# A change to a kernel

A Trainium2 kernel in raw Bass. Each change is traced through the code before it is run; then its result is given, and at the end why.

## The inputs

The reference program's inputs, by name, type and shape:

~~~text
x: float32 [8, 256, 128]
itok_B_0_7: int32 [8]
itok_B_0_3: int32 [8]
L0_cond_wi: float32 [512, 128]
L0_cond_wo: float32 [128, 512]
L0_cond_common_wi_a: float32 [16, 128]
L0_cond_common_wi_b: float32 [512, 16]
L0_cond_common_wo_a: float32 [16, 512]
L0_cond_common_wo_b: float32 [128, 16]
L0_cond_experts_wi_a: float32 [8, 16, 128]
L0_cond_experts_wi_b: float32 [8, 512, 16]
L0_cond_experts_wo_a: float32 [8, 16, 512]
L0_cond_experts_wo_b: float32 [8, 128, 16]
L0_ffn_Wg: float32 [4, 128, 4]
L0_ffn_bg: float32 [4, 4]
L0_ffn_W1: float32 [4, 128, 512]
L0_ffn_b1: float32 [4, 512]
L0_ffn_W2: float32 [4, 512, 128]
L0_ffn_b2: float32 [4, 128]
L1_cond_lora_A: float32 [4, 16, 128]
L1_cond_lora_B: float32 [4, 128, 16]
L1_cond_lang_embed: float32 [4, 128]
L1_ffn_w1_w: float32 [512, 128]
L1_ffn_w1_s: float32 [512]
L1_ffn_w2_w: float32 [512, 128]
L1_ffn_w2_s: float32 [512]
L1_ffn_h1_w: float32 [512, 512]
L1_ffn_h1_s: float32 [512]
L1_ffn_h2_w: float32 [512, 512]
L1_ffn_h2_s: float32 [512]
L1_ffn_w3_w: float32 [128, 512]
L1_ffn_w3_s: float32 [128]
~~~

## The kernel

This version passes the check below. Parts that the changes do not touch are left out, as marked.

~~~python
from contextlib import ExitStack
import concourse.bass as bass
from concourse import mybir
ACT = mybir.ActivationFunctionType
ALU = mybir.AluOpType
AX_X = mybir.AxisListType.X
F32 = mybir.dt.float32
F32R = mybir.dt.float32r
I32 = mybir.dt.int32
P = 128
BATCHES, SEQ, D = 8, 256, 128
TOKENS = BATCHES * SEQ
CHUNK = 512
CHUNKS = TOKENS // CHUNK
PER_CHUNK = CHUNK // SEQ
F = 512
FC = F // P
RANK = 16
LORA_EXPERTS, LANGS = 8, 4
COND_ALPHA = 2.0
EXPERTS, ROUNDS = 4, 4
STEPS = CHUNKS * EXPERTS
BLOCKS = CHUNK // P
EARLY = 6
AHEAD = 4
LORA_W = D + F + F + D
MOE_AT = {0: [0], 1: [1], 2: [2], 3: [3], 4: [4], 5: [5], 6: [6, 7]}
FFN_PIECES = 3 + 2 * FC
WARM = 11
RING = 6
MOE_PIECES = 2 * EXPERTS * F // F
V_B1, V_B2, V_S1, V_S2, V_H1, V_H2, V_S3, V_WG = 0, 16, 20, 24, 28, 32, 36, 37
V_N = V_WG + ROUNDS * EXPERTS
MERGES = 2 * BATCHES + 2
Y_COND = BATCHES
Y_MOE = Y_COND + ROUNDS * STEPS
ADD0 = 2
ADD_MOE = ADD0 + ROUNDS * STEPS
LO_MOE = 2 * ROUNDS * STEPS
Z_ALL = 2 * CHUNKS
GATE_OPS = 11
GATED, H1, H2, W3, PROJECT, MIXTURE = range(6)
FFN_UNITS = ([(GATED, 0, 0), (GATED, 0, 1), (MIXTURE, CHUNKS - 1, 0), (GATED, 0, 2), (GATED, 0, 3)]
             + [(GATED, c, f) for c in range(1, CHUNKS - 1) for f in range(FC)]
             + [(PROJECT, CHUNKS - 1, 0), (H1, 0, 0), (H1, 0, 1), (GATED, CHUNKS - 1, 0), (GATED, CHUNKS - 1, 1),
                (H1, 0, 2), (GATED, CHUNKS - 1, 2), (GATED, CHUNKS - 1, 3), (H1, 0, 3)]
             + [(H1, c, o) for c in range(1, CHUNKS) for o in range(FC)]
             + [(H2, 0, o) for o in range(FC)]
             + [u for c in range(1, CHUNKS) for u in [(H2, c, o) for o in range(FC)] + [(W3, c - 1, 0)]]
             + [(W3, CHUNKS - 1, 0)])
FFN_STAGES = ([(GATED, c) for c in range(CHUNKS - 1)] + [(PROJECT, CHUNKS - 1), (GATED, CHUNKS - 1)]
              + [(H1, c) for c in range(CHUNKS)] + [(H2, 0)]
              + [u for c in range(1, CHUNKS) for u in [(H2, c), (W3, c - 1)]] + [(W3, CHUNKS - 1)])
SLOTS = 5
def hidden_at(kind, c):
    return CHUNKS * kind + c
def wide_at(kind, c):
    return CHUNKS * (kind - H1) + c
def adaln_ffn(nc, x_t, batch_ids, cond_base, lora_all, lang_lora, lang_embed,
              moe_w, vecs, gate_bias, ffn_w, out_t):
    ctx = ExitStack()
    with ctx:
        def sb(name, shape, dt):
            return ctx.enter_context(nc.sbuf_tensor(name, shape, dt))
        def sem(name):
            return ctx.enter_context(nc.semaphore(name))
# ... lines 67 to 69 left out
        xlo = sb("xlo", [P, CHUNKS, CHUNK], F32R)
        moe_hi = sb("moe_hi", [P, 2, EXPERTS * F], F32R)
        moe_lo = sb("moe_lo", [P, 2, EXPERTS * F], F32R)
        ffn_hi = sb("ffn_hi", [P, FFN_PIECES, F], F32R)
        ffn_lo = sb("ffn_lo", [P, FFN_PIECES, F], F32R)
        lang_hi = sb("lang_hi", [P, BATCHES, D], F32R)
        lang_lo = sb("lang_lo", [P, BATCHES, D], F32R)
        hid_hi = sb("hid_hi", [P, 3, FC, CHUNK], F32R)
        hid_lo = sb("hid_lo", [P, 3, FC, CHUNK], F32R)
        act_out = sb("act_out", [P, 2, 2, CHUNK], F32)
        cw_all = sb("cw_all", [P, 2, EXPERTS, CHUNK], F32)
        prod = sb("prod", [P, 2, CHUNK], F32)
        stage = sb("stage", [P, RING * F], F32)
# ... lines 83 to 86 left out
        emb = sb("emb", [P, BATCHES], F32)
        gbias = sb("gbias", [P, ROUNDS * EXPERTS], F32)
        ids = sb("ids", [1, 2 * BATCHES], I32)
        ident = sb("ident", [P, P], F32)
# ... lines 91 to 96 left out
        wins = sb("wins", [P, BLOCKS, EXPERTS], F32)
        chosen = sb("chosen", [P, BLOCKS, EXPERTS], F32)
        top = sb("top", [P, BLOCKS], F32)
        below = sb("below", [P, BLOCKS, EXPERTS], F32)
        below_ch = sb("below_ch", [P, BLOCKS, EXPERTS], F32)
        second = sb("second", [P, BLOCKS], F32)
        half_gap = sb("half_gap", [P, BLOCKS, EXPERTS], F32)
        tanh_gap = sb("tanh_gap", [P, BLOCKS, EXPERTS], F32)
        cw_tok = sb("cw_tok", [P, EXPERTS, BLOCKS], F32)
        cw_row = sb("cw_row", [EXPERTS * BLOCKS, P], F32)
        cw_dram = nc.dram_tensor("cw_dram", [2, EXPERTS * CHUNK], F32).ap()
        base = cur[:, CHUNKS - 2:CHUNKS, :]
        lora = stage[:, 0:2 * LORA_W].rearrange("p (h n) -> p h n", h=2)
        lang_f = [at.rearrange("p h (b n) -> p (h b) n", n=2 * D) for at in (act_out[:, 0, :, :], prod[:])]
        merged = act_out[:, 1, :, :]
        mer_hi = ffn_hi[:, 0:2 * AHEAD, :].rearrange("p (b m) f -> p b m f", m=2)
        mer_lo = ffn_lo[:, 0:2 * AHEAD, :].rearrange("p (b m) f -> p b m f", m=2)
        moe_raw = cw_all[:].rearrange("p s e t -> p s (e t)")
        silu = stage[:, 0:FC * CHUNK].rearrange("p (f t) -> p f t", t=CHUNK)
        ffn_raw = stage[:].rearrange("p (i f) -> p i f", f=F)
        bank = ctx.enter_context(nc.psum_tensor("bank", [P, 8, CHUNK], F32))
        MERGE, GATE, LAST = 6, 7, 1
        x_in = [sem(f"x_in{c}") for c in range(CHUNKS)]
        ids_in, base_in, lang_in, small_in = (sem(n) for n in ("ids_in", "base_in", "lang_in", "small_in"))
        lora_in = [sem(f"lora_in{b}") for b in range(BATCHES)]
        moe_in = [sem(f"moe_in{i}") for i in range(4)]
        ffn_in = [sem(f"ffn_in{i}") for i in range(2)]
        const_done = sem("const_done")
        x0_hi, x0_split = sem("x0_hi"), sem("x0_split")
        merge_done = sem("merge_done")
        merge_free = sem("merge_free")
        mer_hi_done, mer_lo_done = sem("mer_hi_done"), sem("mer_lo_done")
        moe_hi_done, moe_lo_done = sem("moe_hi_done"), sem("moe_lo_done")
        cond_h_done = sem("cond_h_done")
        relu_hi, relu_lo = sem("relu_hi"), sem("relu_lo")
        cond_cur, cond_xhi = sem("cond_cur"), sem("cond_xhi")
        h_done = sem("h_done")
        g_done = sem("g_done")
        hi_done, lo_done = sem("hi_done"), sem("lo_done")
        y_done = sem("y_done")
        prod_done = sem("prod_done")
        add_done = sem("add_done")
        res_done = sem("res_done")
        xhi_done, xs_done = sem("xhi_done"), sem("xs_done")
        logit_done, gate_step, tanh_done = sem("logit_done"), sem("gate_step"), sem("tanh_done")
        cw_done, cw_turned, cw_copied, cw_stored = (
            sem(n) for n in ("cw_done", "cw_turned", "cw_copied", "cw_stored"))
        cw_ready = [sem(f"cw_ready{i}") for i in range(2)]
        ffn_hi_done, ffn_lo_done = sem("ffn_hi_done"), sem("ffn_lo_done")
        low_max_done, low_any_done = sem("low_max_done"), sem("low_any_done")
        proj_done, z_hi = sem("proj_done"), sem("z_hi")
        evac_done = sem("evac_done")
        gated_done, silu_done = sem("gated_done"), sem("silu_done")
        o_done, gelu_done = sem("o_done"), sem("gelu_done")
        low_done = [sem(f"low_done{i}") for i in range(2)]
        out_done = sem("out_done")
        block = ctx.enter_context(nc.Block())
        def lora_rows(b):
            return slice(32 * (b % 4), 32 * (b % 4) + 2 * RANK)
        def merge_bank(m):
            return GATE if m < EARLY and m % 2 == 1 else MERGE
        def project_bank(c):
            return LAST if c == CHUNKS - 1 else GATE
        def out_bank(c):
            return FC - 1 + FC * (c % 2)
        def l1_hidden(parts, mixture, t):
            if t % SLOTS < 3:
                return parts[:, t % SLOTS, :, :]
            return mixture[:, t % SLOTS - 3, :].rearrange("p (i t) -> p i t", t=CHUNK)
        def batch_cols(b):
            return slice(SEQ * (b % PER_CHUNK), SEQ * (b % PER_CHUNK) + SEQ)
        @block.sync
        def _(sp):
            sp.dma_start(ids[:], batch_ids).then_inc(ids_in, 16)
            sp.dma_start(x0[:, 0, :], x_t[:, 0:CHUNK]).then_inc(x_in[0], 16)
            sp.dma_start(base, cond_base).then_inc(base_in, 16)
            sp.wait_ge(ids_in, 16)
            for b in range(BATCHES):
                e = sp.value_load(ids[0:1, b:b + 1], min_val=0, max_val=LORA_EXPERTS - 1)
                sp.dma_start(lora[lora_rows(b), b // 4, :],
                             lora_all[bass.ds(e, 1), :, :].rearrange("e r n -> (e r) n")).then_inc(lora_in[b], 16)
                if b % 2 == 1 and b // 2 + 1 < CHUNKS:
                    c = b // 2 + 1
                    sp.dma_start(x0[:, c, :], x_t[:, c * CHUNK:(c + 1) * CHUNK]).then_inc(x_in[c], 16)
            sp.dma_start(vec[:], vecs).then_inc(small_in, 16)
            sp.dma_start(gbias[:], gate_bias.to_broadcast([P, ROUNDS * EXPERTS])).then_inc(small_in, 16)
            for b in range(BATCHES):
                e = sp.value_load(ids[0:1, BATCHES + b:BATCHES + b + 1], min_val=0, max_val=LANGS - 1)
# ... lines 185 to 188 left out
            def store_gate(slot, copied, read, stored):
                sp.wait_ge(cw_copied, copied)
                if read is not None:
                    sp.wait_ge(cw_ready[slot], read)
                sp.dma_start(cw_dram[slot:slot + 1, :].rearrange("s (r t) -> (s r) t", t=P), cw_row[:])\
                  .then_inc(cw_stored, 16)
                sp.wait_ge(cw_stored, stored)
            def broadcast_gate(slot):
                sp.dma_start(cw_all[:, slot, :, :].rearrange("p e t -> p (e t)"),
                             cw_dram[slot:slot + 1, :].to_broadcast([P, EXPERTS * CHUNK])).then_inc(cw_ready[slot], 16)
            for slot in range(2):
# ... lines 200 to 203 left out
            with sp.Fori(1, ROUNDS * CHUNKS // 2) as pair:
# ... lines 205 to 207 left out
                for slot, (copied, stored, gated) in enumerate(counts):
                    store_gate(slot, copied, read, stored)
                    sp.wait_ge(add_done, gated)
                    broadcast_gate(slot)
            for c in range(CHUNKS):
# ... lines 213 to 216 left out
        def _(pool):
            pool.memset(ident[:], 0.0).then_inc(const_done, 1)
            pool.memset(upper[:], 1.0).then_inc(const_done, 1)
            for i in range(EXPERTS):
                pool.memset(need[:, i:i + 1], 2.0 - i).then_inc(const_done, 1)
            pool.wait_ge(const_done, 2 + EXPERTS)
            pool.affine_select(out=ident[:], in_=ident[:], compare_op=ALU.not_equal, fill=1.0, base=0,
                               pattern=[[-1, P]], channel_multiplier=1).then_inc(const_done, 1)
            pool.affine_select(out=upper[:], in_=upper[:], compare_op=ALU.is_gt, fill=0.0, base=0,
                               pattern=[[-1, EXPERTS], [1, EXPERTS]], channel_multiplier=0).then_inc(const_done, 1)
            for b in range(-1, BATCHES):
                for m in range(2 * b + 5 if b >= 0 else 0, min(2 * b + 7, 2 * BATCHES)):
                    pool.wait_ge(mer_hi_done, m + 1)
                    pool.tensor_tensor(mer_lo[:, m // 2 % AHEAD, m % 2, :], merged[:, m % 2, :],
                                       mer_hi[:, m // 2 % AHEAD, m % 2, :].bitcast(F32), ALU.subtract)\
                        .then_inc(mer_lo_done, 1)
                for i in MOE_AT.get(b, ()):
                    piece = slice((i % EXPERTS) * F, (i % EXPERTS + 1) * F)
                    pool.wait_ge(moe_hi_done, i + 1)
                    pool.tensor_tensor(moe_lo[:, i // EXPERTS, piece], moe_raw[:, i // EXPERTS, piece],
                                       moe_hi[:, i // EXPERTS, piece].bitcast(F32), ALU.subtract)\
                        .then_inc(moe_lo_done, 1)
            def residual(c):
                pool.wait_ge(logit_done, CHUNKS * (ROUNDS - 1) + c + 1)
                pool.wait_ge(xs_done, CHUNKS * (ROUNDS - 1) + c + 1)
                pool.tensor_tensor(cur[:, c, :], cur[:, c, :], x0[:, c, :], ALU.add).then_inc(res_done, 1)
            pool.wait_ge(merge_done, MERGES)
            pool.dma_start(ffn_raw, ffn_w[:, 0:RING, :]).then_inc(ffn_in[0], 16)
            for c in range(CHUNKS - 1):
                residual(c)
            for i in range(FFN_PIECES):
                if i == 2:
                    residual(CHUNKS - 1)
                if i == FFN_PIECES - RING:
                    pool.wait_ge(ffn_lo_done, i)
                    pool.dma_start(ffn_raw[:, 0:i, :], ffn_w[:, RING:FFN_PIECES, :]).then_inc(ffn_in[1], 16)
                pool.wait_ge(ffn_hi_done, i + 1)
                pool.tensor_tensor(ffn_lo[:, i, :], ffn_raw[:, i % RING, :], ffn_hi[:, i, :].bitcast(F32),
                                   ALU.subtract).then_inc(ffn_lo_done, 1)
            pool.wait_ge(low_max_done, FFN_PIECES + 1)
            pool.partition_all_reduce(low_any[:], low_row[:], P, bass.bass_isa.ReduceOp.max).then_inc(low_any_done, 1)
            for c in range(CHUNKS):
                t = hidden_at(GATED, c)
                pool.wait_ge(hi_done, LO_MOE + 2 * t + 1)
                pool.tensor_tensor(l1_hidden(hid_lo, moe_lo, t)[:, 0:2, :], act_out[:, 0, :, :],
                                   l1_hidden(hid_hi, moe_hi, t)[:, 0:2, :].bitcast(F32), ALU.subtract)\
                    .then_inc(low_done[0], 1)
        @block.tensor
        def _(pe):
            def product(out, w_hi, w_lo, r_hi, r_lo, start, stop):
                pe.matmul(out, w_hi, r_hi, start=start, stop=False)
                mm = pe.matmul(out, w_hi, r_lo, start=False, stop=stop and w_lo is None)
                if w_lo is None:
                    return mm
                return pe.matmul(out, w_lo, r_hi, start=False, stop=stop)
            def merge(m):
                if m >= EARLY:
                    pe.wait_ge(merge_free, m)
                elif m >= 2:
                    pe.wait_ge(merge_free, m - 1)
                if m >= 2 * BATCHES:
                    pe.wait_ge(lang_in, 32 * BATCHES)
                    for j in range(4):
                        factors = lang_f[m - 2 * BATCHES][0:RANK, j, :]
                        mm = pe.matmul(bank[:, MERGE, j * D:(j + 1) * D], factors[:, 0:D], factors[:, D:2 * D],
                                       start=True, stop=True)
                    mm.then_inc(merge_done, 1)
                    return
                b, rows, half = m // 2, lora_rows(m // 2), m // 2 // 4
                pe.wait_ge(lora_in[b], 16)
                if m % 2 == 0:
                    pe.matmul(bank[:, merge_bank(m), :], lora[rows, half, 0:D], lora[rows, half, D:D + F],
                              start=True, stop=True).then_inc(merge_done, 1)
                else:
                    for fc in range(FC):
                        a = D + F + fc * P
# ... lines 293 to 295 left out
            def cond_hidden(b):
                pe.wait_ge(mer_lo_done, 2 * b + 1)
                pe.wait_ge(x0_split, b // PER_CHUNK + 1)
                if b >= 2:
                    pe.wait_ge(relu_lo, b - 1)
                cols = batch_cols(b)
                for f in range(FC):
                    w = slice(f * P, (f + 1) * P)
                    mm = product(bank[:, 2 * (b % 2) + f // 2, (f % 2) * SEQ:(f % 2 + 1) * SEQ],
                                 mer_hi[:, b % AHEAD, 0, w], mer_lo[:, b % AHEAD, 0, w],
                                 xhi[:, b // PER_CHUNK, cols], xlo[:, b // PER_CHUNK, cols], True, True)
                mm.then_inc(cond_h_done, 1)
            def cond_out(b):
                c = b // PER_CHUNK
                pe.wait_ge(mer_lo_done, 2 * b + 2)
                pe.wait_ge(relu_lo, b + 1)
                if c >= 2 and b % PER_CHUNK == 0:
                    pe.wait_ge(xs_done, c - 1)
                for fc in range(FC):
                    w = slice(fc * D, (fc + 1) * D)
                    r = slice((fc % 2) * SEQ, (fc % 2 + 1) * SEQ)
                    mm = product(bank[:, 4 + c % 2, batch_cols(b)], mer_hi[:, b % AHEAD, 1, w], mer_lo[:, b % AHEAD, 1, w],
                                 hid_hi[:, b % 2, fc // 2, r], hid_lo[:, b % 2, fc // 2, r], fc == 0, fc == FC - 1)
                mm.then_inc(y_done, 1)
            def logits(c, rnd):
                for t in range(BLOCKS):
                    mm = pe.matmul(bank[:, GATE, t * EXPERTS:(t + 1) * EXPERTS], cur[:, c, t * P:(t + 1) * P],
                                   vec[:, bass.ds(V_WG + EXPERTS * rnd, EXPERTS)], start=True, stop=True)
                mm.then_inc(logit_done, 1)
            def turn_gate(q):
                pe.wait_ge(cw_done, q + 1)
                pe.transpose(bank[0:EXPERTS * BLOCKS, GATE, P:2 * P], cw_tok[:].rearrange("p e t -> p (e t)"),
                             ident[:]).then_inc(cw_turned, 1)
            def expert_in(n, s, rnd):
                c, e = s // EXPERTS, s % EXPERTS
                if e == 0:
                    pe.wait_ge(xs_done, CHUNKS * rnd + c + 1)
                for f in range(FC):
                    if s != 0 or not isinstance(rnd, int) or rnd:
                        pe.wait_ge(g_done, FC * n + f - 3)
                    w = slice(e * F + f * P, e * F + (f + 1) * P)
                    product(bank[:, f, :], moe_hi[:, 0, w], moe_lo[:, 0, w], xhi[:, c, :], xlo[:, c, :],
                            True, True).then_inc(h_done, 1)
            def expert_out(n, s):
                e = s % EXPERTS
                pe.wait_ge(add_done, n + 1)
                for fc in range(FC):
                    if fc % 2 == 0:
                        pe.wait_ge(lo_done, 2 * n + fc // 2 + 1)
                    w = slice(e * F + fc * D, e * F + (fc + 1) * D)
                    mm = product(bank[:, 4 + s % 2, :], moe_hi[:, 1, w], moe_lo[:, 1, w],
                                 hid_hi[:, s % 2, fc, :], hid_lo[:, s % 2, fc, :], fc == 0, fc == FC - 1)
                mm.then_inc(y_done, 1)
            def project(c):
                pe.wait_ge(xs_done, CHUNKS * ROUNDS + c + 1)
                if c == 0:
                    pe.wait_ge(cw_copied, CHUNKS * ROUNDS)
                    pe.wait_ge(merge_free, MERGES)
                elif c < CHUNKS - 1:
                    pe.wait_ge(evac_done, 2 * c)
                else:
                    pe.wait_ge(add_done, ADD_MOE + FC * (c - 1) + LAST // 2 + 1)
                for j in range(PER_CHUNK):
                    b, t = PER_CHUNK * c + j, slice(j * SEQ, (j + 1) * SEQ)
# ... lines 360 to 362 left out
            def round_steps(rnd, last):
                for s in range(STEPS):
                    n = STEPS * rnd + s
                    if s < STEPS - 1:
                        expert_in(n + 1, s + 1, rnd)
                    elif not last:
                        expert_in(n + 1, 0, rnd + 1)
                    c = s // EXPERTS - 1
                    if s == 1:
                        pe.wait_ge(add_done, ADD0 + STEPS * rnd)
                        pe.wait_ge(cw_copied, CHUNKS * rnd + CHUNKS - 1)
                        logits(CHUNKS - 1, rnd)
                    elif s % EXPERTS == 1:
                        if last:
                            project(c)
                        else:
                            pe.wait_ge(add_done, ADD0 + n - 1)
                            pe.wait_ge(cw_copied, CHUNKS * (rnd + 1) + c)
                            logits(c, rnd + 1)
                    if last and s == STEPS - 1:
                        return
                    if last and s == STEPS - 2:
                        pe.wait_ge(low_any_done, 1)
                        pe.reg_load(inexact, low_any[0:1, 0:1].bitcast(I32))
                    expert_out(n, s)
                    if s == 3:
                        turn_gate(CHUNKS * rnd + CHUNKS - 1)
                    elif s % EXPERTS == 3 and not last:
                        turn_gate(CHUNKS * (rnd + 1) + c)
            inexact = pe.alloc_register("inexact")
            pe.wait_ge(const_done, 4 + EXPERTS)
            for i in range(WARM):
                pe.matmul(bank[:, GATE, 0:P], ident[:], ident[:], start=True, stop=True)
            for m in range(EARLY - 1):
                merge(m)
            cond_hidden(0)
            merge(EARLY - 1)
            for b in range(BATCHES):
# ... lines 401 to 404 left out
                    turn_gate(c - 1)
                if 2 * b + 6 < MERGES:
                    merge(2 * b + 6)
                cond_out(b)
                if b % 2 == 0 and c >= 0:
                    if c == 0:
                        pe.wait_ge(small_in, 32)
                    else:
                        pe.wait_ge(cw_copied, c)
                    pe.wait_ge(cond_cur, c + 1)
                    logits(c, 0)
                if 2 * b + 7 < MERGES:
                    merge(2 * b + 7)
            pe.wait_ge(moe_lo_done, MOE_PIECES)
            pe.wait_ge(relu_lo, BATCHES)
            expert_in(0, 0, 0)
            turn_gate(CHUNKS - 2)
            with pe.Fori(0, ROUNDS - 1) as rnd:
                round_steps(rnd, False)
            round_steps(ROUNDS - 1, True)
            def gated(c, f, w_lo):
                at = 2 * f
                if c == 0:
                    if f == 0:
                        pe.wait_ge(evac_done, Z_ALL - 2)
                    if f < 2:
                        pe.wait_ge(g_done, FC * (ROUNDS * STEPS - 1) + 2 * f + 2)
                    elif f == 2:
                        pe.wait_ge(add_done, ADD_MOE)
                elif c < CHUNKS - 1:
                    pe.wait_ge(add_done, ADD_MOE + FC * (c - 1) + f + 1)
                else:
                    at = FC + 2 * (f % 2)
                    if f == 0:
                        pe.wait_ge(evac_done, Z_ALL)
                    pe.wait_ge(add_done, ADD_MOE + FC * c + f - 1)
                w = slice(f * P, (f + 1) * P)
                product(bank[:, at, :], ffn_hi[:, 0, w], w_lo and ffn_lo[:, 0, w], xhi[:, c, :], xlo[:, c, :], True, True)
                product(bank[:, at + 1, :], ffn_hi[:, 1, w], w_lo and ffn_lo[:, 1, w], xhi[:, c, :], xlo[:, c, :],
                        True, True).then_inc(gated_done, 1)
            def contract(out, piece, w, t, w_lo):
                for i in range(FC):
                    if i % 2 == 0:
                        pe.wait_ge(low_done[i // 2], t + 1)
                    at, cols = piece(i, w)
                    mm = product(out, ffn_hi[:, at, cols], w_lo and ffn_lo[:, at, cols],
                                 l1_hidden(hid_hi, moe_hi, t)[:, i, :], l1_hidden(hid_lo, moe_lo, t)[:, i, :],
                                 i == 0, i == FC - 1)
                return mm
            def wide(kind, c, o, w_lo):
                at = wide_at(kind, c)
                if at == 0:
                    pe.wait_ge(add_done, ADD_MOE + FC * (CHUNKS - 2) + o // 2 + 1)
                    if o == LAST:
                        pe.wait_ge(evac_done, Z_ALL)
                elif at == 1:
                    pe.wait_ge(add_done, ADD_MOE + FC * (CHUNKS - 1) + 2 + o // 2 + 1)
                else:
                    pe.wait_ge(gelu_done, FC * (at - 2) + o + 1)
                    if o == FC - 1 and kind == H2 and c >= 2:
                        pe.wait_ge(evac_done, Z_ALL + c - 1)
                first = 2 + FC * (kind - H1)
                contract(bank[:, o + FC * (at % 2), :], lambda i, w: (first + i, w), slice(o * P, (o + 1) * P),
                         hidden_at(kind - 1, c), w_lo).then_inc(o_done, 1)
            def narrow(c, w_lo):
                pe.wait_ge(gelu_done, FC * wide_at(H2, c) + FC)
                contract(bank[:, out_bank(c), :], lambda i, w: (FFN_PIECES - 1, slice(i * P, (i + 1) * P)), None,
                         hidden_at(H2, c), w_lo).then_inc(y_done, 1)
            def ffn(w_lo):
                for kind, c, i in FFN_UNITS:
                    if kind == PROJECT:
                        project(c)
                    elif kind == MIXTURE:
                        expert_out(ROUNDS * STEPS - 1, STEPS - 1)
                    elif kind == GATED:
                        gated(c, i, w_lo)
                    elif kind == W3:
                        narrow(c, w_lo)
                    else:
                        wide(kind, c, i, w_lo)
# ... lines 485 to 489 left out
        def _(act):
            def merged_high(m):
                if m >= 2 * BATCHES:
                    act.wait_ge(merge_done, m + 1)
                    half = m - 2 * BATCHES
                    act.activation(lang_hi[:, 4 * half:4 * half + 4, :].rearrange("p b d -> p (b d)"),
                                   bank[:, MERGE, :], ACT.Copy).then_inc(mer_hi_done, 1)
                    return
                b = m // 2
                act.wait_ge(merge_free, m + 1)
                if b >= AHEAD:
                    act.wait_ge(cond_h_done if m % 2 == 0 else y_done, b - AHEAD + 1)
                act.activation(mer_hi[:, b % AHEAD, m % 2, :], merged[:, m % 2, :], ACT.Copy).then_inc(mer_hi_done, 1)
            def tanh_gate(q):
                act.wait_ge(gate_step, GATE_OPS * q + GATE_OPS)
                act.activation(tanh_gap[:], half_gap[:], ACT.Tanh).then_inc(tanh_done, 1)
            def copy_gate(q, first):
                act.wait_ge(cw_turned, q + 1)
                if not first:
                    act.wait_ge(cw_stored, 16 * q)
                act.activation(cw_row[:], bank[0:EXPERTS * BLOCKS, GATE, P:2 * P], ACT.Copy, scale=0.5)\
                   .then_inc(cw_copied, 1)
            def hidden(n, s, first=False):
                e = s % EXPERTS
                for f in range(FC):
                    if f % 2 == 0 and not first:
                        act.wait_ge(lo_done, 2 * n + f // 2 - 1)
                    act.wait_ge(h_done, FC * n + f + 1)
                    act.activation(act_out[:, f // 2, f % 2, :], bank[:, f, :], ACT.Gelu_apprx_tanh,
                                   bias=vec[:, V_B1 + e * FC + f:V_B1 + e * FC + f + 1]).then_inc(g_done, 1)
                    if f % 2 == 1:
                        if f == 1:
                            act.wait_ge(y_done, Y_COND if first else n + Y_COND - 1)
                        act.wait_ge(g_done, FC * n + f + 1)
                        act.activation(hid_hi[:, s % 2, f - 1:f + 1, :], act_out[:, f // 2, :, :], ACT.Copy)\
                           .then_inc(hi_done, 1)
            def project_high(c):
                act.wait_ge(proj_done, c + 1)
                for j in range(PER_CHUNK):
                    b, t = PER_CHUNK * c + j, slice(j * SEQ, (j + 1) * SEQ)
                    act.activation(xhi[:, c, t], bank[:, project_bank(c), t], ACT.Identity, bias=emb[:, b:b + 1])\
                       .then_inc(z_hi, 1)
            def round_steps(rnd, last):
                for s in range(STEPS):
                    n = STEPS * rnd + s
                    if s <= EXPERTS:
                        if s % EXPERTS == 0:
                            copy_gate(CHUNKS * rnd + CHUNKS - 2 + s // EXPERTS, False)
                    elif s % EXPERTS == 0 and not last:
                        copy_gate(CHUNKS * (rnd + 1) + s // EXPERTS - 2, False)
                    if s < STEPS - 1:
                        hidden(n + 1, s + 1)
                    elif not last:
                        hidden(n + 1, 0)
                    c = s // EXPERTS - 1
                    if s == 2:
                        tanh_gate(CHUNKS * rnd + CHUNKS - 1)
                    elif s % EXPERTS == 1 and s > 1 and last:
                        project_high(c)
                    elif s % EXPERTS == 2 and not last:
                        tanh_gate(CHUNKS * (rnd + 1) + c)
                    if last and s < FFN_PIECES:
                        act.wait_ge(ffn_in[s // RING], 16)
                        act.activation(ffn_hi[:, s, :], ffn_raw[:, s % RING, :], ACT.Copy).then_inc(ffn_hi_done, 1)
            def relu_high(b):
                act.wait_ge(cond_h_done, b + 1)
                if b >= 2:
                    act.wait_ge(y_done, b - 1)
                act.activation(hid_hi[:, b % 2, 0:2, :], bank[:, 2 * (b % 2):2 * (b % 2) + 2, :], ACT.Relu)\
                   .then_inc(relu_hi, 1)
            def conditioned(c):
                act.wait_ge(y_done, PER_CHUNK * (c + 1))
                if c >= CHUNKS - 2:
                    act.wait_ge(merge_free, 2 * BATCHES)
                act.activation(cur[:, c, :], bank[:, 4 + c % 2, :], ACT.Copy).then_inc(cond_cur, 1)
                act.activation(xhi[:, c, :], bank[:, 4 + c % 2, :], ACT.Copy).then_inc(cond_xhi, 1)
            act.wait_ge(const_done, 2 + EXPERTS)
            act.activation(low_any[0:1, :], need[0:1, 0:1], ACT.Gelu_apprx_tanh)
# ... lines 568 to 573 left out
            for b in range(BATCHES):
# ... lines 575 to 579 left out
                if b % 2 == 0 and c + 2 < CHUNKS:
                    act.wait_ge(x_in[c + 2], 16)
                    act.activation(xhi[:, c + 2, :], x0[:, c + 2, :], ACT.Copy).then_inc(x0_hi, 1)
                if b + 1 < BATCHES:
                    relu_high(b + 1)
                if b % 2 == 0 and c >= 1:
                    copy_gate(c - 1, c == 1)
                if 2 * b + 6 < MERGES:
                    merged_high(2 * b + 6)
                for i in MOE_AT.get(b, ()):
                    piece = slice((i % EXPERTS) * F, (i % EXPERTS + 1) * F)
                    act.wait_ge(moe_in[i // 2], 16)
                    act.activation(moe_hi[:, i // EXPERTS, piece], moe_raw[:, i // EXPERTS, piece], ACT.Copy)\
                       .then_inc(moe_hi_done, 1)
                if b % 2 == 1 and b >= 3:
                    tanh_gate(c)
            conditioned(CHUNKS - 1)
            act.wait_ge(mer_lo_done, 2 * BATCHES)
            hidden(0, 0, True)
            with act.Fori(0, ROUNDS - 1) as rnd:
                round_steps(rnd, False)
            round_steps(ROUNDS - 1, True)
            def high(t, pr, done, count):
                if pr == 0 and t < 2:
                    act.wait_ge(y_done, Y_MOE - 1 + t)
                act.wait_ge(done, count)
                act.activation(l1_hidden(hid_hi, moe_hi, t)[:, 2 * pr:2 * pr + 2, :], act_out[:, pr, :, :], ACT.Copy)\
                   .then_inc(hi_done, 1)
            for kind, c in FFN_STAGES:
                if kind == PROJECT:
                    project_high(c)
                elif kind == GATED:
                    t = hidden_at(kind, c)
                    if c == 0:
                        act.wait_ge(ffn_lo_done, FFN_PIECES)
                    for f in range(FC):
                        act.wait_ge(gated_done, FC * c + f + 1)
                        if c >= 1:
                            act.wait_ge(add_done, ADD_MOE + FC * (c - 1) + f + 1)
                        at = 2 * f if c < CHUNKS - 1 else FC + 2 * (f % 2)
                        act.activation(silu[:, f, :], bank[:, at, :], ACT.Silu,
                                       scale=vec[:, V_S1 + f:V_S1 + f + 1]).then_inc(silu_done, 1)
                        if f == 1 and 1 <= c < CHUNKS - 1:
                            high(t - 1, 1, add_done, ADD_MOE + FC * c)
                        elif f == 2:
                            high(t, 0, add_done, ADD_MOE + FC * c + 2)
                    if c >= CHUNKS - 2:
                        high(t, 1, add_done, ADD_MOE + FC * c + FC)
                elif kind < W3:
                    t, at, v = hidden_at(kind, c), wide_at(kind, c), V_H1 if kind == H1 else V_H2
                    for o in range(FC):
                        act.wait_ge(o_done, FC * at + o + 1)
                        if o % 2 == 0:
                            act.wait_ge(low_done[o // 2], t)
                        act.activation(act_out[:, o // 2, o % 2, :], bank[:, o + FC * (at % 2), :], ACT.Gelu,
                                       scale=vec[:, v + o:v + o + 1]).then_inc(gelu_done, 1)
                        if o % 2 == 1:
                            high(t, o // 2, gelu_done, FC * at + o + 1)
        @block.vector
        def _(dve):
            def x0_low(c):
                dve.wait_ge(x0_hi, c + 1)
                dve.tensor_tensor(xlo[:, c, :], x0[:, c, :], xhi[:, c, :].bitcast(F32), ALU.subtract)\
                   .then_inc(x0_split, 1)
            def merged_sum(m):
                if m >= 2 * BATCHES:
                    half = m - 2 * BATCHES
                    dve.wait_ge(mer_hi_done, m + 1)
                    pick = slice(4 * half, 4 * half + 4)
                    dve.tensor_tensor(lang_lo[:, pick, :].rearrange("p b d -> p (b d)"), bank[:, MERGE, :],
                                      lang_hi[:, pick, :].rearrange("p b d -> p (b d)").bitcast(F32),
                                      ALU.subtract).then_inc(merge_free, 1)
                    return
                b = m // 2
                if m == 0:
# ... lines 655 to 660 left out
            def gate_scores(c, rnd):
# ... lines 662 to 665 left out
                dve.tensor_tensor(logit[:], bank[:, GATE, 0:BLOCKS * EXPERTS].rearrange("p (t e) -> p t e", e=EXPERTS),
                                  gbias[:, bass.ds(EXPERTS * rnd, EXPERTS)].unsqueeze(1)
                                  .to_broadcast([P, BLOCKS, EXPERTS]), ALU.add).then_inc(gate_step, 1)
                dve.wait_ge(gate_step, at + 1)
                dve.tensor_tensor(beats[:], logit[:].unsqueeze(3).to_broadcast(shape),
                                  logit[:].unsqueeze(2).to_broadcast(shape), ALU.is_ge).then_inc(gate_step, 1)
                dve.tensor_reduce(top[:], logit[:], AX_X, ALU.max).then_inc(gate_step, 1)
                dve.wait_ge(gate_step, at + 2)
                dve.tensor_tensor(beats_up[:].rearrange("p t i j -> p t (i j)"),
                                  beats[:].rearrange("p t i j -> p t (i j)"),
                                  upper[:].rearrange("p i j -> p (i j)").unsqueeze(1)
                                  .to_broadcast([P, BLOCKS, EXPERTS * EXPERTS]), ALU.mult).then_inc(gate_step, 1)
                dve.wait_ge(gate_step, at + 3)
                dve.tensor_tensor(below[:], logit[:], top[:].unsqueeze(2).to_broadcast([P, BLOCKS, EXPERTS]),
                                  ALU.subtract).then_inc(gate_step, 1)
                dve.wait_ge(gate_step, at + 4)
                dve.tensor_tensor(net[:], beats_up[:], beats_up[:].rearrange("p t i j -> p t j i"),
                                  ALU.subtract).then_inc(gate_step, 1)
                dve.wait_ge(gate_step, at + 6)
                dve.tensor_reduce(wins[:], net[:], AX_X, ALU.add).then_inc(gate_step, 1)
                dve.wait_ge(gate_step, at + 7)
                dve.tensor_tensor(chosen[:], wins[:], need[:].unsqueeze(1).to_broadcast([P, BLOCKS, EXPERTS]),
                                  ALU.is_ge).then_inc(gate_step, 1)
                dve.wait_ge(gate_step, at + 8)
                dve.tensor_tensor(below_ch[:], below[:], chosen[:], ALU.mult).then_inc(gate_step, 1)
                dve.wait_ge(gate_step, at + 9)
                dve.tensor_reduce(second[:], below_ch[:], AX_X, ALU.add).then_inc(gate_step, 1)
                dve.wait_ge(gate_step, at + 10)
                dve.scalar_tensor_tensor(half_gap[:], second[:].unsqueeze(2).to_broadcast([P, BLOCKS, EXPERTS]),
                                         -0.5, below[:], ALU.mult, ALU.add).then_inc(gate_step, 1)
            def gate_weights(q):
                dve.wait_ge(tanh_done, q + 1)
                dve.scalar_tensor_tensor(cw_tok[:].rearrange("p e t -> p t e"), tanh_gap[:], 1.0, chosen[:],
                                         ALU.add, ALU.mult).then_inc(cw_done, 1)
            def hidden_low(n, s):
                for pr in range(2):
                    dve.wait_ge(hi_done, 2 * n + pr + 1)
                    dve.tensor_tensor(hid_lo[:, s % 2, 2 * pr:2 * pr + 2, :], act_out[:, pr, :, :],
                                      hid_hi[:, s % 2, 2 * pr:2 * pr + 2, :].bitcast(F32), ALU.subtract)\
                       .then_inc(lo_done, 1)
            def round_steps(rnd, last):
                for s in range(STEPS):
                    n, c, e = STEPS * rnd + s, s // EXPERTS, s % EXPERTS
                    if s == 3:
                        gate_weights(CHUNKS * rnd + CHUNKS - 1)
                    elif s % EXPERTS == 3 and not last:
                        gate_weights(CHUNKS * (rnd + 1) + c - 1)
                    if s < STEPS - 1:
                        hidden_low(n + 1, s + 1)
                    elif not last:
                        hidden_low(n + 1, 0)
                    if last and e == 1 and c >= 1:
                        project_low(c - 1)
                    if e == 0:
                        dve.wait_ge(cw_ready[c % 2], 16 * (2 * rnd + c // 2 + 1))
                    dve.wait_ge(y_done, Y_COND + n + 1)
                    dve.wait_ge(add_done, n + 1)
                    dve.scalar_tensor_tensor(prod[:, s % 2, :], bank[:, 4 + s % 2, :], vec[:, V_B2 + e:V_B2 + e + 1],
                                             cw_all[:, c % 2, e, :], ALU.add, ALU.mult).then_inc(prod_done, 1)
                    dve.wait_ge(prod_done, n + 1)
                    dve.wait_ge(add_done, ADD0 + n)
                    if last and e == 0:
                        dve.wait_ge(res_done, c + 1)
                    dve.tensor_tensor(cur[:, c, :], cur[:, c, :], prod[:, s % 2, :], ALU.add).then_inc(add_done, 1)
                    if s == 1:
                        gate_scores(CHUNKS - 1, rnd)
                    elif s % EXPERTS == 1 and not last:
                        gate_scores(c - 1, rnd + 1)
                    if last and 1 <= s <= FFN_PIECES:
                        dve.wait_ge(ffn_lo_done, s)
                        dve.tensor_reduce(low_max[:, s - 1:s], ffn_lo[:, s - 1, :].bitcast(F32), AX_X, ALU.max,
                                          apply_absolute_value=True).then_inc(low_max_done, 1)
                    elif last and s == FFN_PIECES + 1:
                        dve.wait_ge(low_max_done, FFN_PIECES)
                        dve.tensor_reduce(low_row[:], low_max[:], AX_X, ALU.max).then_inc(low_max_done, 1)
                    if e == EXPERTS - 1:
                        split_cur(rnd, c)
            def split_cur(rnd, c):
                dve.wait_ge(add_done, ADD0 + STEPS * rnd + EXPERTS * c + EXPERTS)
                dve.tensor_copy(xhi[:, c, :], cur[:, c, :]).then_inc(xhi_done, 1)
                dve.wait_ge(xhi_done, CHUNKS * rnd + c + 1)
                dve.tensor_tensor(xlo[:, c, :], cur[:, c, :], xhi[:, c, :].bitcast(F32), ALU.subtract)\
                   .then_inc(xs_done, 1)
            def project_low(c):
                dve.wait_ge(z_hi, PER_CHUNK * c + PER_CHUNK)
                for j in range(PER_CHUNK):
                    b, t = PER_CHUNK * c + j, slice(j * SEQ, (j + 1) * SEQ)
                    dve.scalar_tensor_tensor(xlo[:, c, t], bank[:, project_bank(c), t], emb[:, b:b + 1],
                                             xhi[:, c, t].bitcast(F32), ALU.add, ALU.subtract).then_inc(evac_done, 1)
            def conditioned_low(c):
                dve.wait_ge(cond_cur, c + 1)
                dve.wait_ge(cond_xhi, c + 1)
                dve.tensor_tensor(xlo[:, c, :], bank[:, 4 + c % 2, :], xhi[:, c, :].bitcast(F32), ALU.subtract)\
                   .then_inc(xs_done, 1)
            def relu_low(b):
                dve.wait_ge(relu_hi, b + 1)
                dve.scalar_tensor_tensor(hid_lo[:, b % 2, 0:2, :], bank[:, 2 * (b % 2):2 * (b % 2) + 2, :], 0.0,
                                         hid_hi[:, b % 2, 0:2, :].bitcast(F32), ALU.max, ALU.subtract)\
                   .then_inc(relu_lo, 1)
# ... lines 765 to 779 left out
                if 2 * b + 6 < MERGES:
                    merged_sum(2 * b + 6)
                if b + 1 < BATCHES:
                    relu_low(b + 1)
                if b % 2 == 1 and c >= 0:
                    gate_weights(c)
                if b % 2 == 0:
                    if c >= 0:
                        conditioned_low(c)
                    if c + 2 < CHUNKS:
                        x0_low(c + 2)
            conditioned_low(CHUNKS - 1)
            dve.wait_ge(xs_done, CHUNKS)
            for i in range(2):
                dve.memset(prod[:, i, :], 0.0).then_inc(add_done, 1)
            hidden_low(0, 0)
            with dve.Fori(0, ROUNDS - 1) as rnd:
                round_steps(rnd, False)
            round_steps(ROUNDS - 1, True)
            def stage_low(t, pr):
                dve.wait_ge(hi_done, LO_MOE + 2 * t + pr + 1)
                dve.tensor_tensor(l1_hidden(hid_lo, moe_lo, t)[:, 2 * pr:2 * pr + 2, :], act_out[:, pr, :, :],
                                  l1_hidden(hid_hi, moe_hi, t)[:, 2 * pr:2 * pr + 2, :].bitcast(F32), ALU.subtract)\
                   .then_inc(low_done[pr], 1)
            for kind, c in FFN_STAGES:
                if kind == PROJECT:
                    project_low(c)
                elif kind == W3:
                    dve.wait_ge(y_done, Y_MOE + c + 1)
                    dve.scalar_tensor_tensor(x0[:, c, :], bank[:, out_bank(c), :], vec[:, V_S3:V_S3 + 1], cur[:, c, :],
                                             ALU.mult, ALU.add).then_inc(evac_done, 1)
                else:
                    t = hidden_at(kind, c)
                    if kind == GATED:
                        for f in range(FC):
                            if f == 2 and 1 <= c < CHUNKS - 1:
                                stage_low(t - 1, 1)
                            dve.wait_ge(silu_done, FC * c + f + 1)
                            if c == 0:
                                dve.wait_ge(lo_done, LO_MOE)
                            elif f % 2 == 0:
                                dve.wait_ge(low_done[f // 2], t)
                            at = 2 * f if c < CHUNKS - 1 else FC + 2 * (f % 2)
                            dve.scalar_tensor_tensor(act_out[:, f // 2, f % 2, :], bank[:, at + 1, :],
                                                     vec[:, V_S2 + f:V_S2 + f + 1], silu[:, f, :],
                                                     ALU.mult, ALU.mult).then_inc(add_done, 1)
                        if c >= CHUNKS - 2:
                            stage_low(t, 1)
                    else:
                        for pr in range(2):
                            stage_low(t, pr)
def kernel(**inputs):
    import numpy as np
    import concourse.bacc as bacc
    from concourse.bass_utils import run_bass_kernel_spmd
    a = {k: np.asarray(v) for k, v in inputs.items()}
    def down(w):
        return w.T.reshape(-1, P, w.shape[0]).transpose(1, 0, 2)
    def cols(v):
        return v.reshape(-1, P).T
    def factors(ia, ib, oa, ob):
        return np.concatenate([ia, np.swapaxes(ib, -1, -2), oa, np.swapaxes(ob, -1, -2)], axis=-1)
    c, f, g = "L0_cond_", "L0_ffn_", "L1_ffn_"
    common, expert = (factors(*(a[f"{c}{kind}_{w}"] for w in ("wi_a", "wi_b", "wo_a", "wo_b")))
                      for kind in ("common", "experts"))
    arrays = {
# ... lines 846 to 853 left out
        "vecs": np.concatenate([cols(a[f + "b1"]), cols(a[f + "b2"]), cols(a[g + "w1_s"]), cols(a[g + "w2_s"]),
                                cols(a[g + "h1_s"]), cols(a[g + "h2_s"]), cols(a[g + "w3_s"]),
                                a[f + "Wg"].transpose(1, 0, 2).reshape(P, ROUNDS * EXPERTS)], axis=1),
        "gate_bias": a[f + "bg"].reshape(1, ROUNDS * EXPERTS),
        "ffn_w": np.concatenate([a[g + "w1_w"].T[:, None, :], a[g + "w2_w"].T[:, None, :], down(a[g + "h1_w"]),
                                 down(a[g + "h2_w"]), down(a[g + "w3_w"]).reshape(P, 1, F)], axis=1),
# ... lines 860 to 862 left out
    args = [nc.dram_tensor(k, v.shape, mybir.dt.from_np(v.dtype), kind="ExternalInput").ap()
            for k, v in arrays.items()]
    out = nc.dram_tensor("out_t", (P, TOKENS), F32, kind="ExternalOutput").ap()
# ... lines 866 to 869 left out
~~~

## The check

Each version is built for the chip and then run in the instruction-level simulator with its race detector on. The run must end, and the outputs must be finite and agree with the reference within bounds. A version can fail by a data race, a semaphore race, a deadlock, NaN or inf, wrong values, a read of memory that it has not written, or a refusal by the build. The simulator fills memory that was never written with NaN and refuses most reads of bytes that still belong to an earlier tile.

## Change 1, to the kernel above

~~~diff
--- before.py
+++ after.py
@@ -40,9 +40,9 @@
 Z_ALL = 2 * CHUNKS
 GATE_OPS = 11
 GATED, H1, H2, W3, PROJECT, MIXTURE = range(6)
-FFN_UNITS = ([(GATED, 0, 0), (GATED, 0, 1), (MIXTURE, CHUNKS - 1, 0), (GATED, 0, 2), (GATED, 0, 3)]
+FFN_UNITS = ([(GATED, 0, 0), (GATED, 0, 1), (GATED, 0, 2), (MIXTURE, CHUNKS - 1, 0), (GATED, 0, 3)]
              + [(GATED, c, f) for c in range(1, CHUNKS - 1) for f in range(FC)]
-             + [(PROJECT, CHUNKS - 1, 0), (H1, 0, 0), (H1, 0, 1), (GATED, CHUNKS - 1, 0), (GATED, CHUNKS - 1, 1),
+             + [(H1, 0, 0), (PROJECT, CHUNKS - 1, 0), (H1, 0, 1), (GATED, CHUNKS - 1, 0), (GATED, CHUNKS - 1, 1),
                 (H1, 0, 2), (GATED, CHUNKS - 1, 2), (GATED, CHUNKS - 1, 3), (H1, 0, 3)]
              + [(H1, c, o) for c in range(1, CHUNKS) for o in range(FC)]
              + [(H2, 0, o) for o in range(FC)]
@@ -115,7 +115,7 @@
         silu = stage[:, 0:FC * CHUNK].rearrange("p (f t) -> p f t", t=CHUNK)
         ffn_raw = stage[:].rearrange("p (i f) -> p i f", f=F)
         bank = ctx.enter_context(nc.psum_tensor("bank", [P, 8, CHUNK], F32))
-        MERGE, GATE, LAST = 6, 7, 1
+        MERGE, GATE, LAST = 6, 7, 3
         x_in = [sem(f"x_in{c}") for c in range(CHUNKS)]
         ids_in, base_in, lang_in, small_in = (sem(n) for n in ("ids_in", "base_in", "lang_in", "small_in"))
         lora_in = [sem(f"lora_in{b}") for b in range(BATCHES)]
@@ -157,8 +157,12 @@
             return GATE if m < EARLY and m % 2 == 1 else MERGE
         def project_bank(c):
             return LAST if c == CHUNKS - 1 else GATE
+        def gated_bank(c, f):
+            return (0, 2, 6, 4)[f] if c < CHUNKS - 1 else FC + 2 * (f % 2)
         def out_bank(c):
             return FC - 1 + FC * (c % 2)
+        def unsplit(t):
+            return cw_all[:, t % 2, :, :] if t < CHUNKS else act_out[:].rearrange("p a b t -> p (a b) t")
         def l1_hidden(parts, mixture, t):
             if t % SLOTS < 3:
                 return parts[:, t % SLOTS, :, :]
@@ -258,7 +262,7 @@
             for c in range(CHUNKS):
                 t = hidden_at(GATED, c)
                 pool.wait_ge(hi_done, LO_MOE + 2 * t + 1)
-                pool.tensor_tensor(l1_hidden(hid_lo, moe_lo, t)[:, 0:2, :], act_out[:, 0, :, :],
+                pool.tensor_tensor(l1_hidden(hid_lo, moe_lo, t)[:, 0:2, :], unsplit(t)[:, 0:2, :],
                                    l1_hidden(hid_hi, moe_hi, t)[:, 0:2, :].bitcast(F32), ALU.subtract)\
                     .then_inc(low_done[0], 1)
         @block.tensor
@@ -423,21 +427,20 @@
                 round_steps(rnd, False)
             round_steps(ROUNDS - 1, True)
             def gated(c, f, w_lo):
-                at = 2 * f
+                at = gated_bank(c, f)
                 if c == 0:
                     if f == 0:
                         pe.wait_ge(evac_done, Z_ALL - 2)
                     if f < 2:
                         pe.wait_ge(g_done, FC * (ROUNDS * STEPS - 1) + 2 * f + 2)
-                    elif f == 2:
-                        pe.wait_ge(add_done, ADD_MOE)
+                    elif f == 3:
+                        pe.wait_ge(prod_done, ROUNDS * STEPS)
                 elif c < CHUNKS - 1:
                     pe.wait_ge(add_done, ADD_MOE + FC * (c - 1) + f + 1)
                 else:
-                    at = FC + 2 * (f % 2)
                     if f == 0:
                         pe.wait_ge(evac_done, Z_ALL)
-                    pe.wait_ge(add_done, ADD_MOE + FC * c + f - 1)
+                    pe.wait_ge(add_done, ADD_MOE + (FC * c if f == 0 else FC * c - 1 if f == 1 else FC * c + f - 1))
                 w = slice(f * P, (f + 1) * P)
                 product(bank[:, at, :], ffn_hi[:, 0, w], w_lo and ffn_lo[:, 0, w], xhi[:, c, :], xlo[:, c, :], True, True)
                 product(bank[:, at + 1, :], ffn_hi[:, 1, w], w_lo and ffn_lo[:, 1, w], xhi[:, c, :], xlo[:, c, :],
@@ -603,7 +606,8 @@
                 if pr == 0 and t < 2:
                     act.wait_ge(y_done, Y_MOE - 1 + t)
                 act.wait_ge(done, count)
-                act.activation(l1_hidden(hid_hi, moe_hi, t)[:, 2 * pr:2 * pr + 2, :], act_out[:, pr, :, :], ACT.Copy)\
+                act.activation(l1_hidden(hid_hi, moe_hi, t)[:, 2 * pr:2 * pr + 2, :], unsplit(t)[:, 2 * pr:2 * pr + 2, :],
+                               ACT.Copy)\
                    .then_inc(hi_done, 1)
             for kind, c in FFN_STAGES:
                 if kind == PROJECT:
@@ -616,8 +620,7 @@
                         act.wait_ge(gated_done, FC * c + f + 1)
                         if c >= 1:
                             act.wait_ge(add_done, ADD_MOE + FC * (c - 1) + f + 1)
-                        at = 2 * f if c < CHUNKS - 1 else FC + 2 * (f % 2)
-                        act.activation(silu[:, f, :], bank[:, at, :], ACT.Silu,
+                        act.activation(silu[:, f, :], bank[:, gated_bank(c, f), :], ACT.Silu,
                                        scale=vec[:, V_S1 + f:V_S1 + f + 1]).then_inc(silu_done, 1)
                         if f == 1 and 1 <= c < CHUNKS - 1:
                             high(t - 1, 1, add_done, ADD_MOE + FC * c)
@@ -798,7 +801,7 @@
             round_steps(ROUNDS - 1, True)
             def stage_low(t, pr):
                 dve.wait_ge(hi_done, LO_MOE + 2 * t + pr + 1)
-                dve.tensor_tensor(l1_hidden(hid_lo, moe_lo, t)[:, 2 * pr:2 * pr + 2, :], act_out[:, pr, :, :],
+                dve.tensor_tensor(l1_hidden(hid_lo, moe_lo, t)[:, 2 * pr:2 * pr + 2, :], unsplit(t)[:, 2 * pr:2 * pr + 2, :],
                                   l1_hidden(hid_hi, moe_hi, t)[:, 2 * pr:2 * pr + 2, :].bitcast(F32), ALU.subtract)\
                    .then_inc(low_done[pr], 1)
             for kind, c in FFN_STAGES:
@@ -815,12 +818,9 @@
                             if f == 2 and 1 <= c < CHUNKS - 1:
                                 stage_low(t - 1, 1)
                             dve.wait_ge(silu_done, FC * c + f + 1)
-                            if c == 0:
-                                dve.wait_ge(lo_done, LO_MOE)
-                            elif f % 2 == 0:
-                                dve.wait_ge(low_done[f // 2], t)
-                            at = 2 * f if c < CHUNKS - 1 else FC + 2 * (f % 2)
-                            dve.scalar_tensor_tensor(act_out[:, f // 2, f % 2, :], bank[:, at + 1, :],
+                            if c >= 2 and f % 2 == 0:
+                                dve.wait_ge(low_done[f // 2], t - 1)
+                            dve.scalar_tensor_tensor(unsplit(t)[:, f, :], bank[:, gated_bank(c, f) + 1, :],
                                                      vec[:, V_S2 + f:V_S2 + f + 1], silu[:, f, :],
                                                      ALU.mult, ALU.mult).then_inc(add_done, 1)
                         if c >= CHUNKS - 2:
~~~

### Trace

1. The hunks in order.
   - `FFN_UNITS`: MIXTURE moves behind `(GATED, 0, 2)`, and `(H1, 0, 0)` moves in front of PROJECT.
   - `LAST`: bank 1 becomes bank 3. It feeds `project_bank`, the wait in `project` and the `o == LAST` wait in `wide`.
   - New `gated_bank`: for c < 3, f = 0..3 use banks 0/1, 2/3, 6/7, 4/5. For c = 3 they use 4/5, 6/7, 4/5, 6/7.
   - New `unsplit(t)`: `cw_all[:, t % 2]` for t < 4, otherwise `act_out`.
   - Pool's low parts read `unsplit`.
   - PE `gated`: the f == 2 wait on `add_done` goes, an f == 3 wait on `prod_done` comes, and the c = 3 counts change.
   - ACT `high` and Silu, DVE `stage_low` and the gated product take the new views and banks. The DVE waits for c = 0 and c = 1 go, and c >= 2 waits for `low_done >= t - 1`.

2. Constants: STEPS 16, 64 steps in all, ADD_MOE 66, Y_MOE 72, LO_MOE 128, Z_ALL 8. `hidden_at(GATED, c)` = c, H1 starts at t = 4 and H2 at t = 8.

3. Are banks 6/7 free for `gated(0, 2)`, which has lost its wait? Bank 6 was last used by the merges, and `project(0)` waits `merge_free, MERGES`. Bank 7 carried logits, turns and projections 0..2. `project(0)` waits `cw_copied, CHUNKS * ROUNDS`, and the f = 0 unit waits `evac_done, Z_ALL - 2` = 6, which is `project_low(0..2)` done. DVE's read follows `z_hi`, so ACT's read is covered too. Closed, and bank 5 is untouched by this unit.

4. Bank 5: MIXTURE is `expert_out(63, 15)`, bank 4 + 1. `gated(0, 3)` then writes 4/5 after `prod_done, ROUNDS * STEPS` = 64. Each step increments `prod_done` once, and count 64 is the read of bank 5 at step 63. Bank 4 was read at step 62. Could this deadlock? DVE's step 63 needs `y_done` 72, which MIXTURE gives and which precedes `gated(0, 3)` on PE. No cycle.

5. Banks 0..3 at c = 0: `g_done` >= 254 for f = 0 covers the reads of banks 0 and 1, and 256 for f = 1 covers 2 and 3. For c = 1, 2 the wait 66 + 4(c-1) + f + 1 is the DVE read of unit (c-1, f), which used the same pair of banks; that read follows `silu_done`, so ACT's read is covered.

6. Unit c = 3, by bank.
   - f = 0 writes 4/5, last used by (2, 3), consumed at 66 + 12 = 78. The code waits 78.
   - f = 1 writes 6/7, last used by (2, 2), consumed at 77. The code waits 66 + 11 = 77.
   - f = 2 needs (3, 0) at 79, and 66 + 12 + 1 = 79.
   - f = 3 needs (3, 1) at 80, and the code gives 80.

   All match.

7. Projection of chunk 3 in bank 3: (2, 1) used 2/3 and is consumed at 76. `project(3)` waits 66 + 8 + 3//2 + 1 = 76. The body of `project` is partly left out; ACT and DVE read `project_bank(c)` = 3. The next writer of bank 3 is `H1(0, 3)`, which waits `evac_done, Z_ALL` because o == LAST. `H1(0, 0)` and `H1(0, 1)` write banks 0 and 1 after 75, which is (2, 0) consumed. `H1(0, 2)` writes bank 2 after 76. H1 for c = 1 uses 4..7 after 81, 81, 82, 82, matching (3, 2) in 4/5 and (3, 3) in 6/7.

8. Does `H1(0, 0)` ahead of PROJECT block? It needs `add_done` 75 and both `low_done` >= 1. `low_done[1]` reaches 1 in DVE's c = 1 stage at f == 2, after `hi_done` 130, which ACT gives at c = 1, f == 1. None of these needs projection 3. ACT reads the H1 bank only in a later stage, by `o_done`. Closed.

9. Who last used `cw_all`? Broadcasts: two before the loop and seven pairs give eight per slot, 128 counts. DVE waits 16 * (6 + 1 + 1) = 128 on each slot in the last round, so no DMA remains in flight. Slot 0 is read until step 59 and slot 1 until step 63. DVE itself waits `prod_done` n+1 after each product, so 64 is met before c = 0 begins writing slot 0 and c = 1 writes slot 1. The older `moe_raw` reads ended before the rounds. The store and broadcast lines shown add no later writer.

10. Reuse of the slots. c = 2 overwrites slot 0 of t = 0: f = 0 waits `low_done[0]` >= 1 (Pool's read of t = 0), f = 2 waits `low_done[1]` >= 1 (`stage_low(0, 1)`). ACT's high copies precede these by `hi_done`. c = 3 overwrites slot 1: f = 0 waits `low_done[0]` >= 2, f = 2 waits `low_done[1]` >= 2, given by `stage_low(1, 1)` at c = 2, f == 2. f = 1 and f = 3 follow the same pair's wait. Slot 0 with t = 2 is not written again.

11. Are the reads after the writes? `high(0, 0)` waits `add_done` 68, units 0 and 1. `high(0, 1)` waits 70, `high(1, 0)` 72, `high(1, 1)` 74, `high(2, 0)` 76, `high(2, 1)` 78, `high(3, 0)` 80, `high(3, 1)` 82. The `hi_done` sequence is 129..136 in this ACT order, matching LO_MOE + 2t + pr + 1 in Pool and DVE. None of these waits for something later on its own queue: `add_done` 74 at c = 2, f == 1 needs only c = 1 products, for which ACT's Silus precede.

12. The removed `lo_done, LO_MOE` protected `act_out` from the gated writes. The next `act_out` writer is now ACT's Gelu of H1 chunk 0, with `low_done[o // 2] >= 4`. Does this cover `hidden_low(63)`? MIXTURE waits `lo_done` 128 before `y_done` 72, DVE's step 63 waits 72, and the gated products leading to `low_done` 4 come after. Closed. `act_out` for t >= 4 flattens (a, b), so rows 2pr..2pr+1 are `act_out[:, pr]`, as before.

13. Hidden slots: `high(0, 0)` writes `hid_hi` slot 0 after `y_done` 71, which is step 62's contraction. t = 1 waits 72. t = 2 uses slot 2. t = 3 uses `moe_hi` half 0, whose last reader `expert_in(63)` is long finished. The removed DVE waits did not guard these; Pool and DVE write `hid_lo` only after `hi_done`, behind the same `y_done` waits.

14. Legality: Pool reads `cw_all` and `hid_hi`, both SBUF. The Trainium skill's PSUM page bars GpSimd from PSUM, and none is touched. DVE's gated product has one PSUM input. Silu's bank `at` and the product's `at + 1` differ, and both engines use the same `gated_bank`. Shapes are [128, 2, 512] and [128, 512]; nothing is allocated anew.

15. Weighing: no fault was found. The riskiest access is the gated output over `cw_all` slot 0 at c = 2, closed by `dve.wait_ge(low_done[f // 2], t - 1)`. Next is `gated(0, 2)` ahead of MIXTURE, closed by `evac_done, Z_ALL - 2`. Doubt remains only for left-out lines, such as the body of `project`. The forecast is a pass.

Verdict before the run: it passes the check (chance of passing: 93 in 100).

### Result

The version passed the check.

## Why change 1 passed

A near version deadlocked:

~~~text
DeadlockException: Deadlock detected!
simulate(): machine quiescent with 46 timeline(s) still parked — deadlock:
  core 0 I-2226: parked on SemWait { wait: SyncWait { sync_type: semaphore, id: 142, ant_name: Some("add_done"), wait_mode: sem_ge_imm, wait_value: Some(67), wait_reg: None }, receive_overhead_ns: 29 }
  core 0 I-2247: parked on Device
~~~

From that version to this one:

~~~diff
--- before.py
+++ after.py
@@ -821,5 +821,5 @@
                             if c >= 2 and f % 2 == 0:
                                 dve.wait_ge(low_done[f // 2], t - 1)
-                                dve.scalar_tensor_tensor(unsplit(t)[:, f, :], bank[:, gated_bank(c, f) + 1, :],
+                            dve.scalar_tensor_tensor(unsplit(t)[:, f, :], bank[:, gated_bank(c, f) + 1, :],
                                                      vec[:, V_S2 + f:V_S2 + f + 1], silu[:, f, :],
                                                      ALU.mult, ALU.mult).then_inc(add_done, 1)
~~~

The change drops the DVE waits for c = 0 and c = 1, so what remains is `if c >= 2 and f % 2 == 0:` guarding only `dve.wait_ge(low_done[f // 2], t - 1)`. The gated product below it must run for all 16 units, raising `add_done` from 66 to 82. Every later wait counts on that.

The near version indented the product under this condition. Chunks 0 and 1 then issue no product, and `add_done` stays at `ADD_MOE` = 66. PE's `gated(1, 0)` waits for 66 + 4·0 + 0 + 1 = 67, which is the printed `wait_value: Some(67)`. That instruction is likely PE's: by the code, ACT stops earlier, in `high(0, 0)`, which wants 68, and so never reaches its own 67. ACT has by then issued three Silus, so DVE lacks the fourth `silu_done` increment. The rule comes from the code: each count waited for needs its increments issued.

The reuse of storage also holds. Chunk 2 overwrites `cw_all` slot 0 only after `low_done[0]` and `low_done[1]` reach 1, chunk 3 overwrites slot 1 after they reach 2. `gated(0, 3)` takes banks 4 and 5 after `prod_done` 64. No run shows what happens without these waits.

On a chip. No chip run of this version is shown, and a pass in the simulator leaves that open.

The trace in hindsight. The forecast was right. Steps 10 and 11 decided it: the `low_done` waits for the reused `cw_all` slots, and the `add_done` counts 68 to 82 behind each high copy. Step 11 took it that all 16 products are issued, the point on which the near version failed. Recounted: `gated` waits 67 to 74 for c = 1 and 2, and 78, 77, 79, 80 for c = 3; `project(3)` 76; `hi_done` 129 to 136; `cw_ready` 128. Steps 3 and 7 lean on `project`, whose body is partly left out, and step 9 on the printed part of the DMA queue. The pass settles those doubts for the simulator only.

To carry over. When a change narrows the condition on a wait inside an unrolled loop, check that the instruction below it still runs on every trip, and recount its semaphore total against the first later wait.
